# A change to a kernel

A Trainium2 kernel in raw Bass for eight cores. Each change is traced through the code before it is run; then its result is given, and at the end why.

## The inputs

From the reference program:

~~~python
kernel_name = 'mk_prb_d1_jaxref_4096_8fb84b'
def setup_inputs(seed: int = 0):
    np.random.seed(seed)
    _w = jnp.asarray
    def _L0_attn_setup():
        import jax, jax.numpy as jnp
        import numpy as np
        EMB = 4096
        HEADS = 32
        SCALE = 4
        D = EMB // HEADS
        HKV = HEADS // SCALE
        B, S = (2, 2048)
        key = jax.random.key(seed)
        ks = jax.random.split(key, 7)
        std = 0.02
        return {'x': jax.random.normal(ks[0], (B, S, EMB), jnp.float32), 'Wq': jax.random.normal(ks[1], (EMB, D, HEADS), jnp.float32) * std, 'bq': jnp.zeros((D, HEADS), jnp.float32), 'Wk': jax.random.normal(ks[2], (EMB, D, HKV), jnp.float32) * std, 'bk': jnp.zeros((D, HKV), jnp.float32), 'Wv': jax.random.normal(ks[3], (EMB, D, HKV), jnp.float32) * std, 'bv': jnp.zeros((D, HKV), jnp.float32)}
    _L0_attn_in = _L0_attn_setup()
    def _L0_ffn_setup():
        import jax, jax.numpy as jnp
        import numpy as np
        SCALING = 32.0 / 16.0
        def _dequantize(qweight, scales, zeros):
            high = (qweight >> 4).astype(jnp.float32)
            low = (qweight & 15).astype(jnp.float32)
            O, half = qweight.shape
            w = jnp.stack([high, low], axis=-1).reshape(O, half * 2)
            return w * scales.astype(jnp.float32)[:, None] + zeros.astype(jnp.float32)[:, None]
        key = jax.random.key(seed)
        ks = jax.random.split(key, 6)
        B, S, IN, OUT, R = (4, 2048, 4096, 4096, 16)
        x = jax.random.normal(ks[0], (B, S, IN), dtype=jnp.float32)
        qweight = jax.random.randint(ks[1], (OUT, IN // 2), 0, 256, dtype=jnp.int32)
        scales = (jax.random.uniform(ks[2], (OUT,), dtype=jnp.float32) * 0.01 + 0.0001).astype(jnp.float16)
        zeros = (jax.random.normal(ks[3], (OUT,), dtype=jnp.float32) * 0.05).astype(jnp.float16)
        lora_A = jax.random.normal(ks[4], (R, IN), dtype=jnp.float32) * (1.0 / np.sqrt(IN))
        lora_B = jax.random.normal(ks[5], (OUT, R), dtype=jnp.float32) * 0.01
        return {'x': x, 'qweight': qweight, 'scales': scales, 'zeros': zeros, 'lora_A': lora_A, 'lora_B': lora_B}
    _L0_ffn_in = _L0_ffn_setup()
    _d = {
        "L0_attn_x": _L0_attn_in["x"],
        "L0_attn_Wq": _L0_attn_in["Wq"],
        "L0_attn_bq": _L0_attn_in["bq"],
        "L0_attn_Wk": _L0_attn_in["Wk"],
        "L0_attn_bk": _L0_attn_in["bk"],
        "L0_attn_Wv": _L0_attn_in["Wv"],
        "L0_attn_bv": _L0_attn_in["bv"],
        "L0_ffn_qweight": _L0_ffn_in["qweight"],
        "L0_ffn_scales": _L0_ffn_in["scales"],
        "L0_ffn_zeros": _L0_ffn_in["zeros"],
        "L0_ffn_lora_A": _L0_ffn_in["lora_A"],
        "L0_ffn_lora_B": _L0_ffn_in["lora_B"],
    }
    _x0 = _d["L0_attn_x"]
    _d["L0_attn_x"] = jax.random.normal(jax.random.fold_in(jax.random.key(seed), 1), (1, 16384, 4096), dtype=_x0.dtype)
    del _x0
    return _d
~~~

## The kernel

This version passes the check below. Parts that the changes do not touch are left out, as marked.

~~~python
import numpy as np
import ml_dtypes
from contextlib import ExitStack
import concourse.bass as bass
import concourse.mybir as mybir
import concourse.bass_utils as _bu
from concourse.bass_utils import run_bass_kernel_spmd
if not getattr(_bu, "_ldw_patched", False):
    _orig_run_command = _bu.run_command
    def _run_command_ldw(cmd, *a, **kw):
        try:
            cmd = ["--enable-ldw-opt=true" if c == "--enable-ldw-opt=false" else c
                   for c in cmd]
        except TypeError:
            pass
        return _orig_run_command(cmd, *a, **kw)
    _bu.run_command = _run_command_ldw
    _bu._ldw_patched = True
F32 = mybir.dt.float32
BF16 = mybir.dt.bfloat16
F16 = mybir.dt.float16
FP8 = mybir.dt.float8e4
I32 = mybir.dt.int32
U8 = mybir.dt.uint8
AF = mybir.ActivationFunctionType
ALU = mybir.AluOpType
AX = mybir.AxisListType
BF = ml_dtypes.bfloat16
NCORES = 8
TOKC = 2048
MT = TOKC // 128
KT = 32
FNB = 8
NU = FNB * MT
NG = TOKC // 16
NH = 2 * NG
INVSQ = 0.08838834764831845
EPS = 1e-5
XS = 512.0
DENSE = (NU - MT) * KT
S0 = 40
HP = 13
AT_MT = 6
AT_LONG = AT_MT + 1
LEAD = 96
TAIL = 160
def hit(s, off, period, n):
    q, r = divmod(s - off, period)
    return q if r == 0 and 0 <= q < n else None
def phased(s, phase, period=HP):
    return s + (S0 + phase - s) % period
def unit_end(u):
    return 32 * (u - MT + 1) + (28 if u % MT == MT - 2 else 0)
def x_slot(u):
    return low_slot(u - 3) + 22 if u >= MT + 3 else -90 + 32 * (u - MT)
def scale_slot(u):
    s = unit_end(u) + 1
    return s if (s - S0) % HP in range(1, AT_MT + 1) else phased(s, 2)
def low_slot(u):
    if u < MT:
        return -1000
    if u % MT == MT - 2:
        ready = scale_slot(u) + 5
        return phased(ready, 0) if ready < S0 + HP * (NH - 1) else unit_end(u) + 18
    ready = scale_slot(u) + 5
    k = -(-(ready - S0) // (2 * HP)) * 2
    return S0 + HP * max(k, 2) if k <= NH else unit_end(u) + 18
def long_slot(p):
    return S0 + HP * p + AT_LONG
NPER = DENSE // HP + 12
STEPS = {}
_scaled = {(scale_slot(u) - S0) // HP for u in range(MT, NU)
           if (scale_slot(u) - S0) % HP > 2}
def _place(step, first, last):
    free = [p for p in range(first, last) if p not in STEPS]
    calm = [p for p in free[:2] if p not in _scaled]
    p = (calm or free)[0]
    STEPS[p] = [step]
    return p
# ... lines 80 to 94 left out
STEP_AT = {long_slot(p): v for p, v in STEPS.items()}
OUT_AT = {v[1:]: s for s, l in STEP_AT.items() for v in l if v[0] == "out"}
RECIP_OF = {s: v[1] for s, l in STEP_AT.items() for v in l if v[0] == "recip"}
OUT_OF = {s: m for (m, i), s in OUT_AT.items() if i == 3}
SPLIT_AT = {v[1]: s for s, l in sorted(STEP_AT.items()) for v in l if v[0] == "split"}
def og_slot(m):
    return OUT_AT[m, 3]
def direct(u):
    return low_slot(u) + 7 > og_slot(u % MT) + 35
RAW_AT = {SPLIT_AT[n - 2] + 10: n for n in range(18, 64)}
SCALE_AT = {}
for _u in range(MT, NU):
    SCALE_AT.setdefault(scale_slot(_u), []).append(_u)
LOW_AT = {}
for _u in range(MT, NU):
    LOW_AT.setdefault(low_slot(_u), []).append(_u)
X_AT = {}
for _u in range(MT + 1, NU):
    X_AT.setdefault(x_slot(_u), []).append(_u)
DIRECT = [u for u in range(NU) if direct(u) and u % MT < MT - 1]
FIXUP = [u for m in range(MT - 1) for u in range(m, NU, MT) if not direct(u)]
LAST = [u for u in range(MT - 1, NU, MT) if not direct(u)]
LAST_AT = {OUT_AT[MT - 1, i // 2] + 3 + 5 * (i % 2): u for i, u in enumerate(LAST)}
FIX_LOAD = {}
FIX_ADD = {}
# ... lines 120 to 137 left out
ADDS = []
for _u in range(NU):
    ADDS.append((ADDS[-1] if ADDS else 0) + (2 if direct(_u) else 1))
def build_program():
    nc = bass.Bass("TRN2", target_bir_lowering=False)
    xin = nc.dram_tensor("xin", [TOKC, 4096], F32, kind="ExternalInput").ap()
    wq = nc.dram_tensor("wq", [8192, 2048], F32, kind="ExternalInput").ap()
    wk = nc.dram_tensor("wk", [256, 16384], F32, kind="ExternalInput").ap()
    wv = nc.dram_tensor("wv", [256, 16384], F32, kind="ExternalInput").ap()
    qt = nc.dram_tensor("qt", [8192, 1024], I32, kind="ExternalInput").ap()
    aaug = nc.dram_tensor("aaug", [128, 544], F32, kind="ExternalInput").ap()
    lorabt = nc.dram_tensor("lorabt", [16, 4096], F32, kind="ExternalInput").ap()
    bqin = nc.dram_tensor("bqin", [1, 4096], F32, kind="ExternalInput").ap()
    bkin = nc.dram_tensor("bkin", [1, 1024], F32, kind="ExternalInput").ap()
    bvin = nc.dram_tensor("bvin", [128, 8], F32, kind="ExternalInput").ap()
    scin = nc.dram_tensor("scin", [1, 4096], F16, kind="ExternalInput").ap()
    zrin = nc.dram_tensor("zrin", [1, 4096], F16, kind="ExternalInput").ap()
    identin = nc.dram_tensor("identin", [128, 128], BF16, kind="ExternalInput").ap()
    maskin = nc.dram_tensor("maskin", [128, 4], BF16, kind="ExternalInput").ap()
    selin = nc.dram_tensor("selin", [128, 512], BF16, kind="ExternalInput").ap()
    lscin = nc.dram_tensor("lscin", [17, 1], F32, kind="ExternalInput").ap()
    out_h = nc.dram_tensor("out", [TOKC, 4096], F32, kind="ExternalOutput").ap()
    wqs_d = nc.dram_tensor("wqs_d", [256, 16384], BF16, kind="Internal").ap()
    qd = nc.dram_tensor("qd", [TOKC, 1024], BF16, kind="Internal").ap()
    kd = nc.dram_tensor("kd", [TOKC, 1024], BF16, kind="Internal").ap()
    vd = nc.dram_tensor("vd", [4096, 512], BF16, kind="Internal").ap()
    bd = nc.dram_tensor("bd", [1, 2048], BF16, kind="Internal").ap()
    od = nc.dram_tensor("od", [TOKC, 1152], F32, kind="Internal").ap()
    ogd = nc.dram_tensor("ogd", [TOKC, 1024], BF16, kind="Internal").ap()
    with ExitStack() as ctx:
        psum = lambda *a: ctx.enter_context(nc.psum_tensor(*a))
        XB = 16512
        TB = XB + 131072
        def sb(name, shape, dtype, off):
            return nc.alloc_sbuf_tensor_at(name, shape, dtype, offset=off).ap()
        xnT = sb("xnT", [128, KT, TOKC], BF16, XB)
        ffw0 = sb("ffw0", [128, 2, 4, 2048], U8, TB)
        rawl = [sb(f"rawl{i}", [128, 1024], U8, TB + off) for i, off in
                enumerate([17472 + 1024 * i for i in range(6)] + [28672, 29696])]
        bqs = sb("bqs", [128, 4, 8], F32, TB + 80640)
        bks = sb("bks", [128, 8], F32, TB + 80768)
        bsum = sb("bsum", [128, 2, 8], BF16, TB + 80800)
        abf = sb("abf", [128, KT, 17], BF16, TB + 16384)
        tl = sb("tl", [128, 2, 512], F32, TB + 18432)
        xrl = sb("xrl", [128, 4, 512], F32, TB + 24576)
        xt0 = sb("xt0", [128, 4096], F32, TB + 32768)
        xt1 = sb("xt1", [128, 4096], F32, TB + 49152)
        xns = sb("xns", [128, 4096], BF16, TB + 65536)
        scl = sb("scl", [128, 512], F16, TB + 73728)
# ... lines 187 to 212 left out
        l1b = sb("l1b", [128, TOKC], BF16, TB + 75776)
# ... lines 214 to 216 left out
        mask = sb("mask", [128, 4], BF16, TB + 80896)
        bvs = sb("bvs", [128, 8], F32, TB + 80928)
        lsc = sb("lsc", [17, 1], F32, TB + 80960)
# ... lines 220 to 227 left out
        ps = psum("ps", [128, 2048], F32)
# ... lines 229 to 232 left out
        def sem(name):
            sems.append(ctx.enter_context(nc.semaphore("s_" + name)))
            return sems[-1]
        s_cst = sem("cst")
# ... lines 237 to 261 left out
        s_ws = sem("ws")
        s_wst = [sem("wst0"), sem("wst1")]
        s_abf = sem("abf")
        s_ones = sem("ones")
        s_lz = sem("lz")
        s_l1 = sem("l1")
        s_l1e = sem("l1e")
        s_rl = [sem(f"rl{i}") for i in range(8)]
        s_raw = [sem("raw0"), sem("raw1")]
        s_dq = sem("dq")
        s_fr = sem("fr")
        s_sc = [sem("sc0"), sem("sc1")]
        s_bz = [sem("bz0"), sem("bz1")]
# ... lines 275 to 309 left out
        def oct_free(e, o):
            blk_i, part = divmod(o, 4)
            if part < 3:
                e.wait_ge(s_wr, 3 * blk_i + part + 1)
            else:
                e.wait_ge(s_dm, 16 * (blk_i + 1))
        def sg_free(e, n):
            if n >= 2:
                e.wait_ge(s_sg[n % 2], 16 * (n // 2))
        def nth(u, n):
            return sum(1 for w in range(MT, u + 1) if w % n == u % n)
        def stored(e, u):
            if u < MT:
                e.wait_ge(s_yl[u % 4], 16 * (u // 4 + 1))
            else:
                e.wait_ge(s_y[u % 3], 16 * nth(u, 3))
        def out_rows(u):
            nb, m = divmod(u, MT)
            return out_h[m * 128:(m + 1) * 128, nb * 512:(nb + 1) * 512]
        def sp_prog(e):
            def wq_load(i):
                if i >= 2:
                    e.wait_ge(s_ws1, i - 1)
                    e.wait_ge(s_ws, i - 1)
                e.dma_start(out=wraw[:, i % 2, :],
                            in_=wq[i * 128:(i + 1) * 128, :]).then_inc(s_wa[i % 2], 16)
            def wq_store(q):
                nb, r = divmod(q, 16)
                e.wait_ge(s_ws, 2 * q + 2)
                e.dma_start(out=wqs_d[nb * 128:(nb + 1) * 128, r * 1024:(r + 1) * 1024],
                            in_=wsum[:, q % 2].rearrange("p k n -> p (k n)")
                            ).then_inc(s_wst[q % 2], 16)
            def wq_next(i):
                if i + 2 < 64:
                    wq_load(i + 2)
                if i % 2 == 1:
                    wq_store(i // 2)
            def y_store(u):
                e.wait_ge(s_add, u + 1)
                e.dma_start(out=out_rows(u), in_=xrl[:, u % 4, :]).then_inc(s_yl[u % 4], 16)
# ... lines 350 to 385 left out
            def kq_load(b):
                if b >= 2:
                    e.wait_ge(s_B, 8 * (b - 1))
                for dst, src in ((kst, kd), (qst, qd)):
                    rows = src[b * 64:(b + 1) * 64, :].rearrange(
                        "(s t) (g d) -> (t g) s d", s=4, g=8)
                    e.dma_start(out=dst[:, b % 2], in_=rows).then_inc(s_kl[b % 2], 16)
            def v_load(m):
                if m >= 2:
                    e.wait_ge(s_av, 16 * (m - 1))
                rows = vd.rearrange("(b t c p) n -> b t p c n", b=2, t=4, c=4)
                for b in range(2):
                    e.dma_start(out=vt[:, m % 2, 4 * b:4 * b + 4, :],
                                in_=rows[b, m // 4][:, :, m % 4 * 128:(m % 4 + 1) * 128]
                                ).then_inc(s_v[m % 2], 16)
            def x_load(u):
                nb, m = divmod(u, MT)
                if u >= MT + 3:
                    stored(e, u - 3)
                e.dma_start(out=xr[:, u % 3, :],
                            in_=xin[m * 128:(m + 1) * 128, nb * 512:(nb + 1) * 512]
                            ).then_inc(s_xr[u % 3], 16)
# ... lines 408 to 467 left out
        def pe_prog(e):
            def turn(m):
                for q in range(4):
                    e.wait_ge(s_xn, 2 * m + 1 + q // 2)
                    if m >= 1:
                        e.wait_ge(s_tv if q < 2 else s_ta, 2 * (m - 1) + q % 2 + 1)
                    for t in range(8):
                        k = 8 * q + t
                        ins = e.transpose(pt[q][:, t * 128:(t + 1) * 128],
                                          xns[:, k * 128:(k + 1) * 128], ident)
                    ins.then_inc(s_tp, 1)
            def bank0(u):
                b = (u + 2) % 3
                return ps[:, b * 512:(b + 1) * 512]
            def bank_free(n):
                if n < 3:
                    e.wait_ge(s_t2, MT - 2 + n)
                elif n == 3:
                    e.wait_ge(s_l1e, MT)
                else:
                    p = n - 4
                    if p < 32:
                        e.wait_ge(s_kq, p + 1)
                    elif p < 64:
                        e.wait_ge(s_ve, p - 31)
                    else:
                        e.wait_ge(s_kq, p - 31)
            def oct_ready(o):
                e.wait_ge(s_wl[o % 6], 16 * (o // 6 + 1))
            e.wait_ge(s_cst, 64)
            def low_rank_0(u):
                e.wait_ge(s_t1, u + 1)
                e.wait_ge(s_l1e, u + 1)
                if u == 0:
                    e.wait_ge(s_bzl, 32)
                e.matmul(bank0(u), l1b[:, u * 128:(u + 1) * 128], bzl,
                         start=True, stop=True, skip_group_check=True).then_inc(s_l2, 1)
            for m in range(MT + 1):
                if m < MT:
                    turn(m)
                if m >= 1:
                    u = m - 1
                    e.wait_ge(s_tv, 2 * m)
                    e.wait_ge(s_ta, 2 * m)
                    if u == 0:
                        e.wait_ge(s_abf, 16)
                    else:
                        e.wait_ge(s_l1e, u)
                    for k in range(KT):
                        ins = e.matmul(ps[0:17, 1536:1664], abf[:, k, :],
                                       xnT[:, k, u * 128:(u + 1) * 128],
                                       start=(k == 0), stop=(k == KT - 1))
                    ins.then_inc(s_l1, 1)
                    if u >= 3:
                        e.wait_ge(s_t2, u - 2)
                    for c in range(8):
                        if u == 0:
                            e.wait_ge(s_dq, c + 1)
                        if c == 4 and u >= 1:
                            low_rank_0(u - 1)
                        for q in range(4):
                            k = 2 * c + q % 2 + 16 * (q // 2)
                            ins = e.matmul(bank0(u), xnT[:, k, u * 128:(u + 1) * 128],
                                           ffw0[:, c // 4, c % 4,
                                                q * 512:(q + 1) * 512].bitcast(FP8),
                                           start=(c == 0 and q == 0), stop=(c == 7 and q == 3),
                                           skip_group_check=True)
                    ins.then_inc(s_main, 1)
            def dense_tokens(blk_i):
                for mg in range(4):
                    for o in range(4):
# ... lines 539 to 541 left out
                        for mm in range(4):
# ... lines 543 to 546 left out
                            for kk in range(8):
                                k = 8 * o + kk
                                ins = e.matmul(ps[:, mm * 512:(mm + 1) * 512],
                                               xnT[:, k, m * 128:(m + 1) * 128],
                                               ring[:, (oo + 4) % 6 * 8 + kk, :],
                                               start=(k == 0), stop=(k == KT - 1))
                            if o == 3:
                                ins.then_inc(s_dm, 1)
                            if n == 1 and o == 0:
                                low_rank_0(MT - 1)
                        if mg == 3 and o < 3:
                            ins.then_inc(s_wr, 1)
            def dense_heads(blk_i):
                for tg in range(4):
                    for o in range(4):
# ... lines 562 to 564 left out
                        for ct in range(4):
# ... lines 566 to 574 left out
                            if o == 3:
                                ins.then_inc(s_dm, 1)
                        if tg == 3 and o < 3:
                            ins.then_inc(s_wr, 1)
            dense_tokens(0)
            dense_tokens(1)
# ... lines 581 to 584 left out
            def dense(s):
                nb, r = divmod(s + 512, 512)
                if r < 448:
                    m, j = divmod(r, 32)
                    c, q = divmod(j, 4)
                else:
                    c, j = divmod(r - 448, 8)
                    m, q = 14 + j // 4, j % 4
                u = nb * MT + m
                if c == 0 and q == 0:
                    if u >= MT + 3:
                        e.wait_ge(s_t2, u - 2)
                    else:
                        e.wait_ge(s_tv, 2 * MT)
                        e.wait_ge(s_ta, 2 * MT)
                if m == 0 and q == 0:
                    e.wait_ge(s_dq, 8 * nb + c + 1)
                k = 2 * c + q % 2 + 16 * (q // 2)
                hb = 2 * nb - 1 + c // 4
                ins = e.matmul(pd[u % 3][:, :], xnT[:, k, m * 128:(m + 1) * 128],
                               ffw[:, hb % 3, c % 4, q * 512:(q + 1) * 512].bitcast(FP8),
                               start=(c == 0 and q == 0), stop=(c == 7 and q == 3),
                               skip_group_check=True)
                if c == 7 and q == 3:
                    ins.then_inc(s_main, 1)
                elif m == 15 and q == 3 and c < 4:
                    ins.then_inc(s_fr, 1)
            def low_rank(u):
                nb, m = divmod(u, MT)
                e.wait_ge(s_t1, u + 1)
                if m == 0:
                    e.wait_ge(s_bz[nb % 2], 32 * ((nb - 1) // 2 + 1))
                e.matmul(pd[u % 3][:, :], l1b[0:17, m * 128:(m + 1) * 128], bz[:, nb % 2, :],
                         start=True, stop=True, skip_group_check=True).then_inc(s_l2, 1)
            def scores(H):
                g, hh = divmod(H, 2)
# ... lines 621 to 625 left out
                for j in (2 * hh, 2 * hh + 1):
                    ins = e.matmul(ps[:, j * 512:(j + 1) * 512],
                                   qst[32 * j:32 * j + 32, (g // 4) % 2, g % 4, :],
                                   kbd[32 * j:32 * j + 32].rearrange("p i e -> p (i e)"),
                                   start=True, stop=True, skip_group_check=True)
                ins.then_inc(s_A, 1)
            def turn_max(H):
                hh = H % 2
                e.wait_ge(s_mx, H + 1)
                e.matmul(ps[:, hh * 1024:hh * 1024 + 128], mx[:, hh, :], ident,
                         start=True, stop=True, skip_group_check=True).then_inc(s_mt, 1)
            def scores_t(H):
                g, hh = divmod(H, 2)
# ... lines 639 to 647 left out
                for i in range(4):
                    for j in (2 * hh, 2 * hh + 1):
                        ins = e.matmul(ps[:, j * 512 + i * 128:j * 512 + (i + 1) * 128],
                                       sel[32 * j:32 * j + 32, i, :], mts[32 * j:32 * j + 32, :],
                                       start=False, stop=True, skip_group_check=True)
                ins.then_inc(s_B, 1)
            def values(H):
                g, hh = divmod(H, 2)
# ... lines 656 to 665 left out
                for j in (2 * hh, 2 * hh + 1):
                    for i in range(4):
                        t = 4 * j + i
                        ins = e.matmul(pa[32 * i:32 * i + 9, j * 128:(j + 1) * 128],
                                       vt[:, m % 2, :, (g % 8) * 16 + t],
                                       et[:, t * 128:(t + 1) * 128],
                                       start=True, stop=True, skip_group_check=True)
                ins.then_inc(s_av, 1)
            for s in range(DENSE + TAIL):
                k = hit(s, S0, HP, NH + 2)
                if k is not None:
                    if k >= 2:
                        values(k - 2)
# ... lines 679 to 682 left out
                H = hit(s, S0 + AT_MT, HP, NH)
                if H is not None:
                    turn_max(H)
                for u in LOW_AT.get(s, ()):
                    low_rank(u)
                if s < DENSE:
                    dense(s)
        def dve_prog(e):
            def tile_stats(m):
                if m >= 1:
                    e.wait_ge(s_st, 3 * m)
                for j in range(8):
                    if j % 2 == 0:
                        e.wait_ge(s_x[m % 2][j // 2], 16 * (m // 2 + 1))
                    ins = e.bn_stats(out=stats[:, j, :], in_=xt[m % 2][:, j * 512:(j + 1) * 512])
                ins.then_inc(s_st, 1)
                e.wait_ge(s_st, 3 * m + 1)
                e.bn_aggr(out=mv, in_=stats).then_inc(s_st, 1)
                e.wait_ge(s_st, 3 * m + 2)
                if m >= 1:
                    e.wait_ge(s_xn, 2 * m)
                e.wait_ge(s_sq, m + 1)
                e.reciprocal(rstd[:, 0:1], std).then_inc(s_st, 1)
                e.wait_ge(s_st, 3 * m + 3)
                e.tensor_scalar(rstd[:, 1:2], mv[:, 0:1], rstd[:, 0:1], -1.0, ALU.mult,
                                ALU.mult).then_inc(s_rs, 1)
            def tile_evict(m):
                for q in range(2):
                    e.wait_ge(s_tp, 4 * m + q + 1)
                    e.tensor_copy(xnT[:, 8 * q:8 * q + 8, m * 128:(m + 1) * 128],
                                  pt[q].rearrange("p (k t) -> p k t", k=8)).then_inc(s_tv, 1)
            def kq_evict(n):
                blk_i = n // 16
                e.wait_ge(s_dm, n + 1)
                if n == 0:
                    e.wait_ge(s_bl, 16)
                sg_free(e, n)
                e.tensor_tensor(stg[:, n % 2, :], ps[:, (n % 4) * 512:(n % 4 + 1) * 512],
                                bias[:, blk_i if blk_i < 2 else blk_i - 2, :],
                                ALU.add).then_inc(s_kq, 1)
            def wq_sum1(i):
                e.wait_ge(s_wa[i % 2], 16 * (i // 2 + 1))
                e.tensor_tensor(wraw[:, i % 2, 0:1024], wraw[:, i % 2, 0:1024],
                                wraw[:, i % 2, 1024:2048], ALU.add).then_inc(s_ws1, 1)
            def wq_sum2(i):
                q = i // 2
                e.wait_ge(s_ws1, i + 1)
                if i % 2 == 0 and q >= 2:
                    e.wait_ge(s_wst[q % 2], 16 * (q // 2))
                e.tensor_tensor(wsum[:, q % 2, i % 2, :], wraw[:, i % 2, 0:512],
                                wraw[:, i % 2, 512:1024], ALU.add).then_inc(s_ws, 1)
            def split_0(n):
                e.wait_ge(s_rl[n], 16)
                src = rawl[n]
                e.tensor_scalar(ffw0[:, n // 4, n % 4, 0:1024], src, 4, None,
                                ALU.logical_shift_right)
                e.tensor_scalar(ffw0[:, n // 4, n % 4, 1024:2048], src, 15, None,
                                ALU.bitwise_and).then_inc(s_dq, 1)
            def split(n, half):
# ... lines 742 to 744 left out
                if half == 1:
                    e.tensor_scalar(ffw[:, hb % 3, c % 4, 1024:2048], src, 15, None,
                                    ALU.bitwise_and).then_inc(s_dq, 1)
                    return
                e.wait_ge(s_raw[n % 2], 16 * (n // 2 - 3))
                if nb == 1:
                    e.wait_ge(s_dm, 80)
                elif c < 4:
                    if nb >= 3:
                        e.wait_ge(s_main, 16 * (nb - 1))
                    else:
                        e.wait_ge(s_dm, 96)
                else:
                    e.wait_ge(s_fr, 4 * (nb - 2) + c - 3)
                e.tensor_scalar(ffw[:, hb % 3, c % 4, 0:1024], src, 4, None,
                                ALU.logical_shift_right)
            def lora_evict(m):
                if m == 0:
                    e.wait_ge(s_cst, 64)
                    e.wait_ge(s_lz, 2)
                e.wait_ge(s_l1, m + 1)
                e.tensor_scalar(l1b[0:17, m * 128:(m + 1) * 128], ps[0:17, 1536:1664], lsc[:, 0:1],
                                None, ALU.mult).then_inc(s_l1e, 1)
            def scale_0(u):
                e.wait_ge(s_main, u + 1)
                if u == 0:
                    e.wait_ge(s_scl, 16)
                if u >= 2:
                    e.wait_ge(s_add, u - 1)
                b = (u + 2) % 3
                e.tensor_tensor(tl[:, u % 2, :], ps[:, b * 512:(b + 1) * 512], scl,
                                ALU.mult).then_inc(s_t1, 1)
            def add_low_0(u):
                e.wait_ge(s_l2, u + 1)
                e.wait_ge(s_t1, u + 1)
                b = (u + 2) % 3
                e.tensor_tensor(tl[:, u % 2, :], ps[:, b * 512:(b + 1) * 512], tl[:, u % 2, :],
                                ALU.add).then_inc(s_t2, 1)
            tile_stats(0)
            e.wait_ge(s_br, 32)
            e.tensor_scalar(bsum[:, 0, :], bks, XS, None, ALU.mult).then_inc(s_bias, 1)
            e.tensor_tensor(bqs[:, 0:2, :], bqs[:, 0:2, :], bqs[:, 2:4, :],
                            ALU.add).then_inc(s_bias, 1)
            e.wait_ge(s_bias, 2)
            e.tensor_tensor(bqs[:, 0, :], bqs[:, 0, :], bqs[:, 1, :],
                            ALU.add).then_inc(s_bias, 1)
            e.wait_ge(s_bias, 3)
            e.tensor_scalar(bsum[:, 1, :], bqs[:, 0, :], XS, None,
                            ALU.mult).then_inc(s_bias, 1)
            tile_stats(1)
            tile_evict(0)
            for n in range(5):
# ... lines 797 to 800 left out
            for m in range(1, MT + 2):
                if 3 <= m <= MT:
                    tile_evict(m - 1)
                if m >= 2:
                    scale_0(m - 2)
                if m + 1 < MT:
                    tile_stats(m + 1)
                if 1 <= m <= MT:
                    lora_evict(m - 1)
                if m >= 2:
                    add_low_0(m - 2)
            e.memset(mx, 0.0).then_inc(s_zero, 1)
            e.wait_ge(s_ta, 2 * MT)
            e.memset(pa[:, :], 0.0).then_inc(s_zero, 1)
# ... lines 815 to 840 left out
            def row_max(H):
                hh = H % 2
                e.wait_ge(s_A, H + 1)
                dst = mx[:, hh, 64 * hh:64 * hh + 64].rearrange("p (j c) -> p j c", j=2)[:, :, 0:4]
                e.reduce_max(dst, ps[:, hh * 1024:(hh + 1) * 1024].rearrange(
                    "p (j i e) -> p j i e", j=2, i=4), axis=AX.X).then_inc(s_mx, 1)
            def max_rows(H):
                hh = H % 2
                p0 = 64 * hh
                e.wait_ge(s_mt, H + 1)
                if H >= 2:
                    e.wait_ge(s_B, H - 1)
                mt = ps[p0:p0 + 64, hh * 1024:hh * 1024 + 128]
                e.tensor_copy(mts[p0:p0 + 64, :], mt).then_inc(s_r, 1)
            def scale(u):
                nb, m = divmod(u, MT)
                e.wait_ge(s_main, u + 1)
                if m == 0:
                    e.wait_ge(s_sc[nb % 2], 16 * ((nb - 1) // 2 + 1))
                if u >= MT + 2:
                    e.wait_ge(s_add, ADDS[u - 2])
                e.tensor_tensor(tt[:, u % 2, :], pd[u % 3][:, :], sc[:, nb % 2, :],
                                ALU.mult).then_inc(s_t1, 1)
            def add_low(u):
                e.wait_ge(s_l2, u + 1)
                e.wait_ge(s_t1, u + 1)
                e.tensor_tensor(tt[:, u % 2, :], pd[u % 3][:, :], tt[:, u % 2, :],
                                ALU.add).then_inc(s_t2, 1)
            def attn_recip(m):
                e.wait_ge(s_od, 16 * (m + 1))
                e.reciprocal(ods[:, 8, :], ods[:, 8, :]).then_inc(s_og, 1)
# ... lines 872 to 884 left out
            for s in range(DENSE + TAIL):
                H = hit(s, S0 + 1, HP, NH)
                if H is not None:
                    row_max(H)
                H = hit(s, S0 + AT_MT + 1, HP, NH)
                if H is not None:
                    max_rows(H)
                for u in SCALE_AT.get(s, ()):
# ... lines 893 to 895 left out
                for what, n, *part in STEP_AT.get(s, ()):
                    if what == "split":
                        split(n, *part)
                    elif what == "recip":
                        attn_recip(n)
                    else:
                        attn_out(n, *part)
        def act_prog(e):
            e.dma_start(out=ident, in_=identin).then_inc(s_cst, 16)
            e.dma_start(out=mask, in_=maskin).then_inc(s_cst, 16)
            e.dma_start(out=bvs, in_=bvin).then_inc(s_cst, 16)
            e.dma_start(out=lsc, in_=lscin).then_inc(s_cst, 16)
            e.dma_start(out=bks, in_=bkin.rearrange("o (p c) -> p (o c)", p=128)
                        ).then_inc(s_br, 16)
            e.dma_start(out=bqs, in_=bqin.rearrange("o (j p c) -> p (o j) c", j=4, p=128)
                        ).then_inc(s_br, 16)
            e.wait_ge(s_eps, 1)
            e.activation(lnc[:, 4:5], epsc, AF.Sqrt)
            for m in range(MT):
# ... lines 915 to 933 left out
            def kq_store(n):
                blk_i, r = divmod(n, 16)
                dst, nb = (kd, blk_i) if blk_i < 2 else (qd, blk_i - 4)
                e.wait_ge(s_kq, n + 1 if blk_i < 2 else n - 31)
                e.dma_start(out=dst[r * 128:(r + 1) * 128, nb * 512:(nb + 1) * 512],
                            in_=stg[:, n % 2, :]).then_inc(s_sg[n % 2], 16)
            for n in range(32):
                kq_store(n)
            e.wait_ge(s_cst, 64)
            for n in range(32, 64):
                vb, r = divmod(n - 32, 16)
                tg, ct = divmod(r, 4)
                h = 4 * vb + ct
                e.wait_ge(s_dm, n + 1)
                sg_free(e, n)
                e.activation(stg[:, n % 2, :], ps[:, (n % 4) * 512:(n % 4 + 1) * 512],
                             AF.Identity, bias=bvs[:, h:h + 1], scale=1.0 / XS).then_inc(s_ve, 1)
                e.wait_ge(s_ve, n - 31)
# ... lines 952 to 955 left out
            def exps(H):
                hh = H % 2
                e.wait_ge(s_B, H + 1)
                if H >= 2:
                    e.wait_ge(s_av, H - 1)
                e.activation(et[:, hh * 1024:(hh + 1) * 1024],
                             ps[:, hh * 1024:(hh + 1) * 1024], AF.Exp,
                             scale=INVSQ / (XS * XS)).then_inc(s_ex, 1)
            def evict_av(g):
                e.wait_ge(s_av, 2 * g + 2)
                if g >= 1:
                    e.wait_ge(s_as, 64 * g)
                e.activation(avs, pa[:, :], AF.Identity).then_inc(s_ev, 1)
                e.wait_ge(s_ev, g + 1)
                rows = od[g * 16:(g + 1) * 16, :].rearrange(
                    "(j i) (h d) -> i h j d", i=4, h=9)
                for i in range(4):
                    e.dma_start(out=rows[i],
                                in_=avs[32 * i:32 * i + 9, :].rearrange("h (j d) -> h j d", j=4)
                                ).then_inc(s_as, 16)
            for s in range(DENSE + TAIL):
                H = hit(s, S0 + HP + 1, HP, NH)
# ... lines 978 to 992 left out
        def pool_prog(e):
            e.memset(epsc, EPS / (XS * XS)).then_inc(s_eps, 1)
            e.memset(bzl, 0.0).then_inc(s_lz, 1)
            e.memset(l1b, 0.0).then_inc(s_lz, 1)
            def raw_load_0(n):
                e.dma_start(out=rawl[n], in_=qt[n * 128:(n + 1) * 128, :]).then_inc(s_rl[n], 16)
            def octet(o):
                a = (o + 4) % 6
                blk_i, part = divmod(o, 4)
                if o < 16:
                    src, nb = (wk, blk_i) if blk_i < 2 else (wv, blk_i - 2)
                else:
                    src, nb = wqs_d, blk_i - 4
                    for i in range(2):
                        e.wait_ge(s_wst[i], 16 * (8 * nb + 2 * part + 2))
                e.dma_start(out=ring[:, a * 8:(a + 1) * 8, :].rearrange("p k n -> p (k n)"),
                            in_=src[nb * 128:(nb + 1) * 128, part * 4096:(part + 1) * 4096]
                            ).then_inc(s_wl[o % 6], 16)
            def oct_landed(o):
                e.wait_ge(s_wl[o % 6], 16 * (o // 6 + 1))
            def keep_x(m):
                e.wait_ge(s_x[m % 2][0], 16 * (m // 2 + 1))
                if m >= 4:
                    stored(e, m - 4)
                e.tensor_copy(xrl[:, m % 4, :], xt[m % 2][:, 0:512]).then_inc(s_cp, 1)
            def add_x_0(u):
                e.wait_ge(s_t2, u + 1)
                e.wait_ge(s_cp, u + 1)
                e.tensor_tensor(xrl[:, u % 4, :], xrl[:, u % 4, :], tl[:, u % 2, :],
                                ALU.add).then_inc(s_add, 1)
            keep_x(0)
            e.wait_ge(s_x[0][3], 16)
            for n in range(2):
                raw_load_0(n)
            e.dma_start(out=abf.rearrange("p k r -> p (k r)"), in_=aaug).then_inc(s_abf, 16)
            e.wait_ge(s_x[1][1], 16)
            for n in range(2, 8):
                raw_load_0(n)
            keep_x(1)
            e.wait_ge(s_lz, 2)
            e.dma_start(out=bzl[0:16, :], in_=lorabt[:, 0:512]).then_inc(s_bzl, 16)
            e.dma_start(out=bzl[16:17, :], in_=zrin[:, 0:512]).then_inc(s_bzl, 16)
            e.wait_ge(s_dq, 8)
            for m in range(1, MT + 2):
                if m + 1 < MT:
                    keep_x(m + 1)
# ... lines 1039 to 1047 left out
                if m >= 2:
                    add_x_0(m - 2)
            e.wait_ge(s_l1, MT)
            e.wait_ge(s_add, MT)
            oct_landed(3)
# ... lines 1053 to 1061 left out
            def raw_load(n):
                if n >= 2:
                    e.wait_ge(s_dq, n - 1)
                e.dma_start(out=raw[:, n % 2, :],
                            in_=qt[n * 128:(n + 1) * 128, :]).then_inc(s_raw[n % 2], 16)
            def bz_load(nb):
                if nb >= 3:
                    e.wait_ge(s_l2, 16 * (nb - 1))
                e.dma_start(out=bz[0:16, nb % 2, :],
                            in_=lorabt[:, nb * 512:(nb + 1) * 512]).then_inc(s_bz[nb % 2], 16)
                e.dma_start(out=bz[16:17, nb % 2, :],
                            in_=zrin[:, nb * 512:(nb + 1) * 512]).then_inc(s_bz[nb % 2], 16)
            e.wait_ge(s_ws, 64)
            bz_load(1)
            bz_load(2)
            for n in range(8, 18):
                raw_load(n)
            e.wait_ge(s_dm, 96)
            e.memset(vt[:, :, 8, :], 1.0).then_inc(s_ones, 1)
            e.wait_ge(s_cst, 64)
            def diagonal(g, dst, src, prior, prior_n):
                b = g // 4
                e.wait_ge(s_kl[b % 2], 32 * (b // 2 + 1))
                if g >= 1:
                    e.wait_ge(prior, prior_n)
                e.tensor_tensor(dst, src[:, b % 2, g % 4, :].unsqueeze(1).broadcast_to([128, 4, 128]),
                                mask[:, 0:4].unsqueeze(2).broadcast_to([128, 4, 128]),
                                ALU.mult).then_inc(s_kb, 1)
            def add_x(u):
# ... lines 1091 to 1107 left out
            def add_og(u):
                nb, m = divmod(u, MT)
                i = FIXUP.index(u)
                e.wait_ge(s_fl[i % 4], 16 * (i // 4 + 1))
                e.wait_ge(s_og, 5 * m + 2 + nb // 2)
                y = fy[i % 4].rearrange("p (c j) -> p c j", j=4)
                e.tensor_tensor(y, y, og[:, nb * 128:(nb + 1) * 128].unsqueeze(2).broadcast_to(
                    [128, 128, 4]), ALU.add).then_inc(s_fx, 1)
            def add_last(u):
                nb = u // MT
                i = LAST.index(u)
                e.wait_ge(s_zl[i], 16)
                e.wait_ge(s_og, 5 * (MT - 1) + 2 + nb // 2)
                y = fz[i].rearrange("p (c j) -> p c j", j=4)
                e.tensor_tensor(y, y, og[:, nb * 128:(nb + 1) * 128].unsqueeze(2).broadcast_to(
                    [128, 128, 4]), ALU.add).then_inc(s_zx, 1)
# ... lines 1124 to 1148 left out
def _host_layouts(Wq, bq, Wk, bk, Wv, bv, qweight, lora_A, lora_B):
# ... lines 1150 to 1163 left out
    qt_t = qweight.T.reshape(8, 2, 128, 8, 512).transpose(3, 0, 2, 1, 4).reshape(8192, 1024)
    a_aug = np.ones((4096, 17), dtype=np.float32)
    a_aug[:, 0:16] = lora_A[:, perm_i].T
    aaug_t = a_aug.reshape(32, 128, 17).transpose(1, 0, 2).reshape(128, 544)
    return dict(wq=np.ascontiguousarray(wq_t), wk=np.ascontiguousarray(wk_t),
                wv=np.ascontiguousarray(wv_t), bqin=np.ascontiguousarray(bq_p),
                bkin=np.ascontiguousarray(bk_p), bvin=np.ascontiguousarray(bv_p),
                qt=np.ascontiguousarray(qt_t), aaug=np.ascontiguousarray(aaug_t),
                lorabt=np.ascontiguousarray(lora_B.T))
def _constants():
    p = np.arange(128)
    mask = np.zeros((128, 4), dtype=np.float32)
    sel = np.zeros((128, 4, 128), dtype=np.float32)
    for i in range(4):
        mask[:, i] = (p // 8) % 4 == i
        sel[p % 32 == i, i, :] = -1.0
    lsc = np.full((17, 1), 2.0 / XS, dtype=np.float32)
    lsc[16] = 1.0 / XS
    return dict(identin=np.eye(128, dtype=BF), maskin=mask.astype(BF),
                selin=sel.reshape(128, 512).astype(BF), lscin=lsc)
def kernel(L0_attn_x, L0_attn_Wq, L0_attn_bq, L0_attn_Wk, L0_attn_bk, L0_attn_Wv,
           L0_attn_bv, L0_ffn_qweight, L0_ffn_scales, L0_ffn_zeros, L0_ffn_lora_A,
           L0_ffn_lora_B):
    shared = _host_layouts(np.asarray(L0_attn_Wq), np.asarray(L0_attn_bq),
                           np.asarray(L0_attn_Wk), np.asarray(L0_attn_bk),
                           np.asarray(L0_attn_Wv), np.asarray(L0_attn_bv),
                           np.asarray(L0_ffn_qweight), np.asarray(L0_ffn_lora_A),
                           np.asarray(L0_ffn_lora_B))
    shared.update(_constants())
    shared["scin"] = np.ascontiguousarray(np.asarray(L0_ffn_scales).reshape(1, 4096))
    shared["zrin"] = np.ascontiguousarray(np.asarray(L0_ffn_zeros).reshape(1, 4096))
    x2 = np.asarray(L0_attn_x).reshape(16384, 4096)
    in_maps = []
    for core in range(NCORES):
        m = dict(shared)
        m["xin"] = np.ascontiguousarray(x2[core * TOKC:(core + 1) * TOKC])
        in_maps.append(m)
    nc = build_program()
    res = run_bass_kernel_spmd(nc, in_maps, core_ids=list(range(NCORES)))
    out = np.concatenate([r["out"] for r in res.results], axis=0)
    return out.reshape(1, 16384, 4096)
~~~

## The check

Each version is built for the chip and then run in the instruction-level simulator with its race detector on. The run must end, and the outputs must be finite and agree with the reference within bounds. A version can fail by a data race, a semaphore race, a deadlock, NaN or inf, wrong values, a read of memory that it has not written, or a refusal by the build. The simulator fills memory that was never written with NaN and refuses most reads of bytes that still belong to an earlier tile.

## Change 1, to the kernel above

~~~diff
--- before.py
+++ after.py
@@ -155,6 +155,7 @@
     identin = nc.dram_tensor("identin", [128, 128], BF16, kind="ExternalInput").ap()
     maskin = nc.dram_tensor("maskin", [128, 4], BF16, kind="ExternalInput").ap()
     selin = nc.dram_tensor("selin", [128, 512], BF16, kind="ExternalInput").ap()
+    sumin = nc.dram_tensor("sumin", [128, 17], F32, kind="ExternalInput").ap()
     lscin = nc.dram_tensor("lscin", [17, 1], F32, kind="ExternalInput").ap()
     out_h = nc.dram_tensor("out", [TOKC, 4096], F32, kind="ExternalOutput").ap()
     wqs_d = nc.dram_tensor("wqs_d", [256, 16384], BF16, kind="Internal").ap()
@@ -177,6 +178,8 @@
         bqs = sb("bqs", [128, 4, 8], F32, TB + 80640)
         bks = sb("bks", [128, 8], F32, TB + 80768)
         bsum = sb("bsum", [128, 2, 8], BF16, TB + 80800)
+        l1p = sb("l1p", [128, 128], F32, TB + 79872)
+        sums = sb("sums", [128, 17], F32, TB + 81248)
         abf = sb("abf", [128, KT, 17], BF16, TB + 16384)
         tl = sb("tl", [128, 2, 512], F32, TB + 18432)
         xrl = sb("xrl", [128, 4, 512], F32, TB + 24576)
@@ -265,6 +268,8 @@
         s_ones = sem("ones")
         s_lz = sem("lz")
         s_l1 = sem("l1")
+        s_lp = sem("lp")
+        s_ls = sem("ls")
         s_l1e = sem("l1e")
         s_rl = [sem(f"rl{i}") for i in range(8)]
         s_raw = [sem("raw0"), sem("raw1")]
@@ -494,7 +499,7 @@
                         e.wait_ge(s_kq, p - 31)
             def oct_ready(o):
                 e.wait_ge(s_wl[o % 6], 16 * (o // 6 + 1))
-            e.wait_ge(s_cst, 64)
+            e.wait_ge(s_cst, 80)
             def low_rank_0(u):
                 e.wait_ge(s_t1, u + 1)
                 e.wait_ge(s_l1e, u + 1)
@@ -511,18 +516,28 @@
                     e.wait_ge(s_ta, 2 * m)
                     if u == 0:
                         e.wait_ge(s_abf, 16)
+                        e.wait_ge(s_lz, 3)
                     else:
-                        e.wait_ge(s_l1e, u)
+                        e.wait_ge(s_lp, u)
                     for k in range(KT):
-                        ins = e.matmul(ps[0:17, 1536:1664], abf[:, k, :],
+                        j = k % 4
+                        ins = e.matmul(ps[32 * j:32 * j + 17, 1536:1664], abf[:, k, :],
                                        xnT[:, k, u * 128:(u + 1) * 128],
-                                       start=(k == 0), stop=(k == KT - 1))
+                                       start=(k < 4), stop=(k >= KT - 4),
+                                       skip_group_check=True)
                     ins.then_inc(s_l1, 1)
                     if u >= 3:
                         e.wait_ge(s_t2, u - 2)
                     for c in range(8):
                         if u == 0:
                             e.wait_ge(s_dq, c + 1)
+                        if c == 3:
+                            e.wait_ge(s_lp, u + 1)
+                            if u >= 1:
+                                e.wait_ge(s_l1e, u)
+                            e.matmul(ps[0:17, 1664:1792], sums, l1p,
+                                     start=True, stop=True,
+                                     skip_group_check=True).then_inc(s_ls, 1)
                         if c == 4 and u >= 1:
                             low_rank_0(u - 1)
                         for q in range(4):
@@ -688,10 +703,12 @@
                 if s < DENSE:
                     dense(s)
         def dve_prog(e):
-            def tile_stats(m):
+            def tile_stats(m, parts=None):
                 if m >= 1:
                     e.wait_ge(s_st, 3 * m)
                 for j in range(8):
+                    if j == 4 and parts is not None:
+                        parts_evict(parts)
                     if j % 2 == 0:
                         e.wait_ge(s_x[m % 2][j // 2], 16 * (m // 2 + 1))
                     ins = e.bn_stats(out=stats[:, j, :], in_=xt[m % 2][:, j * 512:(j + 1) * 512])
@@ -758,12 +775,17 @@
                     e.wait_ge(s_fr, 4 * (nb - 2) + c - 3)
                 e.tensor_scalar(ffw[:, hb % 3, c % 4, 0:1024], src, 4, None,
                                 ALU.logical_shift_right)
+            def parts_evict(m):
+                e.wait_ge(s_l1, m + 1)
+                if m >= 1:
+                    e.wait_ge(s_ls, m)
+                e.tensor_copy(l1p, ps[:, 1536:1664]).then_inc(s_lp, 1)
             def lora_evict(m):
                 if m == 0:
-                    e.wait_ge(s_cst, 64)
-                    e.wait_ge(s_lz, 2)
-                e.wait_ge(s_l1, m + 1)
-                e.tensor_scalar(l1b[0:17, m * 128:(m + 1) * 128], ps[0:17, 1536:1664], lsc[:, 0:1],
+                    e.wait_ge(s_cst, 80)
+                    e.wait_ge(s_lz, 3)
+                e.wait_ge(s_ls, m + 1)
+                e.tensor_scalar(l1b[0:17, m * 128:(m + 1) * 128], ps[0:17, 1664:1792], lsc[:, 0:1],
                                 None, ALU.mult).then_inc(s_l1e, 1)
             def scale_0(u):
                 e.wait_ge(s_main, u + 1)
@@ -780,6 +802,7 @@
                 b = (u + 2) % 3
                 e.tensor_tensor(tl[:, u % 2, :], ps[:, b * 512:(b + 1) * 512], tl[:, u % 2, :],
                                 ALU.add).then_inc(s_t2, 1)
+            e.memset(ps[:, 1536:1664], 0.0).then_inc(s_lz, 1)
             tile_stats(0)
             e.wait_ge(s_br, 32)
             e.tensor_scalar(bsum[:, 0, :], bks, XS, None, ALU.mult).then_inc(s_bias, 1)
@@ -804,8 +827,10 @@
                 if m >= 2:
                     scale_0(m - 2)
                 if m + 1 < MT:
-                    tile_stats(m + 1)
-                if 1 <= m <= MT:
+                    tile_stats(m + 1, m - 1)
+                elif m <= MT:
+                    parts_evict(m - 1)
+                if m <= MT:
                     lora_evict(m - 1)
                 if m >= 2:
                     add_low_0(m - 2)
@@ -905,6 +930,7 @@
             e.dma_start(out=mask, in_=maskin).then_inc(s_cst, 16)
             e.dma_start(out=bvs, in_=bvin).then_inc(s_cst, 16)
             e.dma_start(out=lsc, in_=lscin).then_inc(s_cst, 16)
+            e.dma_start(out=sums, in_=sumin).then_inc(s_cst, 16)
             e.dma_start(out=bks, in_=bkin.rearrange("o (p c) -> p (o c)", p=128)
                         ).then_inc(s_br, 16)
             e.dma_start(out=bqs, in_=bqin.rearrange("o (j p c) -> p (o j) c", j=4, p=128)
@@ -939,7 +965,7 @@
                             in_=stg[:, n % 2, :]).then_inc(s_sg[n % 2], 16)
             for n in range(32):
                 kq_store(n)
-            e.wait_ge(s_cst, 64)
+            e.wait_ge(s_cst, 80)
             for n in range(32, 64):
                 vb, r = divmod(n - 32, 16)
                 tg, ct = divmod(r, 4)
@@ -1029,7 +1055,7 @@
             for n in range(2, 8):
                 raw_load_0(n)
             keep_x(1)
-            e.wait_ge(s_lz, 2)
+            e.wait_ge(s_lz, 3)
             e.dma_start(out=bzl[0:16, :], in_=lorabt[:, 0:512]).then_inc(s_bzl, 16)
             e.dma_start(out=bzl[16:17, :], in_=zrin[:, 0:512]).then_inc(s_bzl, 16)
             e.wait_ge(s_dq, 8)
@@ -1078,7 +1104,7 @@
                 raw_load(n)
             e.wait_ge(s_dm, 96)
             e.memset(vt[:, :, 8, :], 1.0).then_inc(s_ones, 1)
-            e.wait_ge(s_cst, 64)
+            e.wait_ge(s_cst, 80)
             def diagonal(g, dst, src, prior, prior_n):
                 b = g // 4
                 e.wait_ge(s_kl[b % 2], 32 * (b // 2 + 1))
@@ -1179,7 +1205,8 @@
         sel[p % 32 == i, i, :] = -1.0
     lsc = np.full((17, 1), 2.0 / XS, dtype=np.float32)
     lsc[16] = 1.0 / XS
-    return dict(identin=np.eye(128, dtype=BF), maskin=mask.astype(BF),
+    sums = (p[:, None] % 32 == np.arange(17)[None, :]).astype(np.float32)
+    return dict(sumin=sums, identin=np.eye(128, dtype=BF), maskin=mask.astype(BF),
                 selin=sel.reshape(128, 512).astype(BF), lscin=lsc)
 def kernel(L0_attn_x, L0_attn_Wq, L0_attn_bq, L0_attn_Wk, L0_attn_bk, L0_attn_Wv,
            L0_attn_bv, L0_ffn_qweight, L0_ffn_scales, L0_ffn_zeros, L0_ffn_lora_A,
~~~

### Trace

1. The hunks in order.
 - `sumin` [128,17] F32 is a new input.
 - `l1p` is F32 [128,128] at TB+79872 (512 bytes). `sums` is F32 [128,17] at TB+81248 (68 bytes).
 - `s_lp` and `s_ls` are new semaphores.
 - PE waits for `s_cst` 80. The low-rank product goes to four column groups of `ps[...,1536:1664]`, and a matmul by `sums` writes `ps[0:17,1664:1792]`. The wait `s_l1e, u` before the parts becomes `s_lp, u`.
 - DVE: `tile_stats` takes `parts`; `parts_evict` is new; `lora_evict` reads 1664:1792 after `s_ls`; a PSUM memset adds a third `s_lz` increment; the loop calls change.
 - ACT loads `sums`. The waits at 64 become 80, and those at `s_lz` 2 become 3.
 - The host builds `sums`.

2. Space. TB = 16512 + 131072 = 147584. `sums` ends at 147584 + 81316 = 228900, below 229376. `l1p` covers 79872 to 80384: `l1b` ends at 75776 + 4096 = 79872, and `bqs` starts at 80640. Some neighbouring allocations are left out, so an alias with them cannot be settled from the print. If it is the later `mx`, the DVE memset of `mx` follows `lora_evict(15)`, which waits for `s_ls` 16, the last read of `l1p`.

3. Are the new operands legal and written? `sums` comes by the fifth ACT DMA, and PE waits for 5·16 = 80. `l1p` is written on all 128 partitions by `tensor_copy` from one PSUM input. Partitions 17–31 of each quadrant are never named by a matmul; the memset of `ps[:, 1536:1664]` fills them with zeros, and PE waits for `s_lz` 3 before u = 0. The total of `s_lz` is 2 from Pool and 1 from DVE, so 3 is met only by all three. The output starts 0, 32, 64 and 96 with M = 17 match the form of `values`, `pa[32*i:32*i+9]`, with K = 128. Both operands of the sum matmul are fp32.

4. Values. k = 0, 1, 2, 3 start quadrants 0 to 3, and k = 28 to 31 end them; each quadrant gets eight k. The Trainium skill's PSUM page says `first_mm` clears bits per bank and written quadrant, so the four groups do not disturb one another. The sum matmul's start clears quadrant 0 of bank 3 after that quadrant's group has ended and been copied. `p % 32 == c` for c < 17 adds rows c, 32+c, 64+c and 96+c, the right fold. Rows 17–31 carry zero weight.

5. Could it deadlock? On DVE m=1, `tile_stats(2, 0)` runs `parts_evict(0)` before j = 4, needing `s_l1` 1. PE reaches that after turn(1) and tile 0's evictions, all issued earlier. `lora_evict(0)` needs `s_ls` 1, which PE gives at c = 3 after `s_lp` 1 and four `s_dq`. A middle trip, m=8: `parts_evict(7)`, then `lora_evict(7)`, then `add_low_0(6)` needing `s_l2` 7, issued at c = 4 of u = 7 after `s_l1e` 7. At m=15 the `elif` runs `parts_evict(14)`; at m=16 `parts_evict(15)`; at m=17 neither runs. The sixteen calls are complete, and no printed cycle appears.

6. `l1p` reuse: `parts_evict(m)` waits for `s_ls` m, so PE's read of the previous sum is over. The PE read waits for `s_lp` u+1. Both directions are ordered by semaphores.

7. Bank 3 is columns 1536 to 2047, so parts and sum share one bank. PE writes parts(u+1) in quadrant 0 while `lora_evict(u)` reads partitions 0–16 at 1664:1792. The bytes differ, but the same PSUM page says two engines at one bank and quadrant collide even at disjoint columns. The old wait `s_l1e, u` ordered this; the new wait `s_lp, u` covers only the copy of the parts. Is another order left?

8. For u ≥ 1: parts(u+1) run in PE trip m = u+2, behind `s_tv` ≥ 2u+4, which means `tile_evict(u+1)`. DVE issues that at trip u+2, after `lora_evict(u)` of trip u+1. The skill calls the VectorE queue strict FIFO, and `split_0` also signals two writes by the second alone. For u = 1, parts(2) need `s_tv` 6, from `tile_evict(2)` in trip 3, after `lora_evict(1)` in trip 2. That order holds on through parts(15), which need `tile_evict(15)` of trip 16.

9. For u = 0 it does not. Parts(1) run in PE trip 2 behind `s_tv` ≥ 4, that is `tile_evict(1)`. The loop calls `tile_evict` only for `3 <= m <= MT`, hence tiles 2 to 15, so tile 1 is evicted before the loop (its line is left out). `lora_evict(0)` is in trip 1, later. `s_lp` ≥ 1 is met inside `tile_stats(2)`. turn(2) waits for `s_xn` 5 and 6, the ACT output for tile 2; the DVE input to that is `tile_stats(2)`, whose last instruction also comes before `lora_evict(0)`. The ACT lines are left out. `s_t2` applies only from u = 3.

10. So nothing printed orders the read `lora_evict(0)` before the write `ps[32 * j:32 * j + 17, 1536:1664]`, j = 0, of u = 1. The later wait for `s_l1e` stands at c == 3, after those 32 matmuls. In likely timing the eviction is short, while ACT must normalise 4096 columns and PE must do 32 transposes first, so actual overlap is improbable. A detector that works by order rather than by time would still see it.

11. Other bank-3 pairs: `parts_evict(u)` precedes sum(u) by `s_lp` u+1 and parts(u+1) likewise; sum(u+1) waits for `s_l1e` u+1. `dense_tokens` enters bank 3 behind `s_l1e` MT. Banks 0 to 2 keep their waits.

12. Weighing: values, space and progress hold on the printed lines. The one fault found is the PE write of parts(1) against the DVE read in `lora_evict(0)`, same bank and quadrant, without an ordering wait. The forecast is a PSUM bank race, with a pass possible if only overlapping times or bytes are compared.

Verdict before the run: it fails with a data race (chance of passing: 45 in 100).

### Result

The version failed with a data race.

~~~text
PsumBankConflict: PSUM bank conflict (core 0): PE WRITE(ps) and the earlier DVE READ(ps) both use PSUM bank 7, partitions 0-31, and nothing orders them: the earlier instruction is DVE instruction #60 and engine PE is only synchronized with DVE instructions through #59.
Prior Instruction I-17992 : DVE TensorScalarPtr out=[dt.bfloat16@l1b_98_set:[[2048, 17], [1, 128]]] in=[dt.float32@ps_set+1664:[[2048, 17], [1, 128]], dt.float32@lsc_104_set:[[1, 17], [1, 1]]] op0=AluOpType.mult reverse0=False op1=AluOpType.bypass reverse1=False apply_transpose=False is_tensor_scalar_addr=False is_scalar_tensor_tensor=False is_tensor_tensor_scan=False negate_second_output=False  update:S[s_l1e]++1
Current Instruction I-2019 :  PE Matmult out=[dt.float32@ps_set+1536:[[2048, 17], [1, 128]]] in=[dt.bfloat16@xnT_43_set+128:[[65536, 128], [1, 128]], dt.bfloat16@abf_58_set:[[544, 128], [1, 17]]] start_tensor_calc=True stop_tensor_calc=False tile_size=(128, 32) tile_position=(0, 0) 
~~~

## Trying a fix

Steps 9 and 10 found it: I-2019, writing `ps_set+1536` from `xnT_43_set+128`, starts parts(1); I-17992, DVE #60 reading `ps_set+1664`, is `lora_evict(0)`. PE knows DVE only through #59. The replaced wait `e.wait_ge(s_lp, u)` caused this; `s_l1e` must return there.

~~~diff
--- before.py
+++ after.py
@@ -519,5 +519,5 @@
                         e.wait_ge(s_lz, 3)
                     else:
-                        e.wait_ge(s_lp, u)
+                        e.wait_ge(s_l1e, u)
                     for k in range(KT):
                         j = k % 4
~~~

`s_l1e` at u orders `lora_evict(u - 1)` before parts(u), and PE already waited for `s_lp` u before the previous sum. DVE reaches that eviction in trip u with `s_ls` u from PE's previous trip, so no cycle appears. No count or space total changes. What remains is a hidden fault: an alias of `l1p` or `sums` in left-out allocations, or a left-out wait on `s_cst`. A pass is likely. Chance of passing: 88 in 100.

The patched version passed the check.

The pass confirms the order and shows that the check finds no second fault; the patched version was not run on a chip. It cures the fault and gives up overlap with `lora_evict` only at u = 1, since `s_tv` already ordered the later ones. The wait `s_l1e, u` at `c == 3` is now redundant. "The replaced wait `e.wait_ge(s_lp, u)`" is misworded: that line is the replacement, and the replaced wait was `s_l1e, u`.

## Why change 1 failed

The deciding rule is the checker's own: PSUM accesses by two engines are compared by bank and partitions. The Trainium skill's PSUM page gives the same rule, disjoint columns included. Before the change, `e.wait_ge(s_l1e, u)` stood ahead of the first low-rank matmul for u ≥ 1, and `s_l1e` rises only when the eviction has completed. The change waits there for `s_lp`, which counts only the copy of the parts, and for u = 1 no other wait reaches past the last instruction of `tile_stats(2)`, just before `lora_evict(0)`.

On a chip an overlap would raise `PSUM_COLLISION` and corrupt data. Nothing forbids the overlap, though timing makes it unlikely (not run).

The trace in hindsight. The forecast was right, by the real cause. Steps 7, 9 and 10 decided it. Recounted, the space total (228900), the `s_tv` values, `s_xn` 5 and 6, and the sixteen `parts_evict` calls hold. Step 9 rested on left-out lines for `tile_evict(1)` and ACT; the message confirms its conclusion. Step 10's "improbable" is a timing guess. Step 12's doubt whether the checker compares only times or bytes is settled: it goes by order, and by bank and partitions. The pass of the patched version settles, for the simulator, step 2's alias doubt and the legality in step 3, since it keeps those lines.

To carry over. When the wait ahead of a PSUM write is exchanged for another, as here for a copy's semaphore, check that every access another engine may still have pending in that bank and quadrant, at any columns, is ordered before the write, on the first trips as well as the middle ones.
